# A change to a kernel

A Trainium2 kernel in raw Bass for eight cores. Each change is traced through the code before it is run; then its result is given, and at the end why.

## The inputs

The reference program's inputs, by name, type and shape, before any split over the cores:

~~~text
L0_attn_hidden_states: float32 [4, 2048, 2048]
L0_attn_Wq: float32 [2048, 2048]
L0_attn_bq: float32 [2048]
L0_attn_Wk: float32 [512, 2048]
L0_attn_bk: float32 [512]
L0_attn_Wv: float32 [512, 2048]
L0_attn_bv: float32 [512]
L0_attn_Wo: float32 [2048, 2048]
L0_ffn_down_w: float32 [2048, 1024]
L0_ffn_down_b: float32 [1024]
L0_ffn_up_w: float32 [1024, 2048]
L0_ffn_up_b: float32 [2048]
L0_ffn_router_w: float32 [2048, 8]
L0_ffn_router_b: float32 [8]
L0_ffn_shared_w1: float32 [1024, 1024]
L0_ffn_shared_b1: float32 [1024]
L0_ffn_shared_w2: float32 [1024, 1024]
L0_ffn_shared_b2: float32 [1024]
L0_ffn_core_w: float32 [2048, 2048]
L0_ffn_core_b: float32 [2048]
L0_ffn_e0_w1: float32 [1024, 1024]
L0_ffn_e0_b1: float32 [1024]
L0_ffn_e0_w2: float32 [1024, 1024]
L0_ffn_e0_b2: float32 [1024]
L0_ffn_e1_w1: float32 [1024, 2048]
L0_ffn_e1_b1: float32 [2048]
L0_ffn_e1_w2: float32 [2048, 1024]
L0_ffn_e1_b2: float32 [1024]
L0_ffn_e2_w1: float32 [1024, 3072]
L0_ffn_e2_b1: float32 [3072]
L0_ffn_e2_w2: float32 [3072, 1024]
L0_ffn_e2_b2: float32 [1024]
L0_ffn_e3_w1: float32 [1024, 4096]
L0_ffn_e3_b1: float32 [4096]
L0_ffn_e3_w2: float32 [4096, 1024]
L0_ffn_e3_b2: float32 [1024]
L0_ffn_e4_w1: float32 [1024, 1024]
L0_ffn_e4_b1: float32 [1024]
L0_ffn_e4_w2: float32 [1024, 1024]
L0_ffn_e4_b2: float32 [1024]
L0_ffn_e5_w1: float32 [1024, 2048]
L0_ffn_e5_b1: float32 [2048]
L0_ffn_e5_w2: float32 [2048, 1024]
L0_ffn_e5_b2: float32 [1024]
L0_ffn_e6_w1: float32 [1024, 3072]
L0_ffn_e6_b1: float32 [3072]
L0_ffn_e6_w2: float32 [3072, 1024]
L0_ffn_e6_b2: float32 [1024]
L0_ffn_e7_w1: float32 [1024, 4096]
L0_ffn_e7_b1: float32 [4096]
L0_ffn_e7_w2: float32 [4096, 1024]
L0_ffn_e7_b2: float32 [1024]
~~~

## The kernel

This version passes the check below.

~~~python
import numpy as np
import ml_dtypes
import concourse.bass as bass
import concourse.mybir as mybir
from concourse.bass_utils import run_bass_kernel_spmd
F32 = mybir.dt.float32
BF16 = mybir.dt.bfloat16
I32 = mybir.dt.int32
AF = mybir.ActivationFunctionType
ALU = mybir.AluOpType
AX = mybir.AxisListType
HID = 2048
T = 1024
L = 1024
NE = 8
HE = [1024, 2048, 3072, 4096, 1024, 2048, 3072, 4096]
NCH = [h // 128 for h in HE]
CH_BASE = np.cumsum([0] + NCH).tolist()
NCH_TOT = sum(NCH)
EPS_ATTN = 1e-6
EPS_LN = 1e-5
CAP = [448, 320, 256, 192, 448, 320, 256, 192]
STRIDE = 1032
GROUPS = [(e, g) for e in range(NE) for g in range(HE[e] // 1024)]
NG = len(GROUPS)
WQ0, WO0, DN0, SW1, CO0 = 2, 6, 10, 12, 13
EX0 = 17
SW2 = EX0 + 2 * NG
UP0 = SW2 + 1
NBLK = UP0 + 2
class Count:
    def __init__(self, handle):
        self.h = handle
        self.v = 0
class Lane:
    def __init__(self, count):
        self.count = count
        self.q = []
        self.seen = {}
    def after(self, *toks):
        for tok in toks:
            if tok is None:
                continue
            c, val = tok
            if self.seen.get(id(c), 0) >= val:
                continue
            self.seen[id(c)] = val
            self.q.append(lambda eng, h=c.h, val=val: eng.wait_ge(h, val))
    def do(self, fn, *toks):
        self.after(*toks)
        self.q.append(fn)
    def step(self, fn, *toks):
        self.after(*toks)
        c = self.count
        c.v += 1
        self.q.append(lambda eng, h=c.h: fn(eng).then_inc(h, 1))
        return (c, c.v)
    def dma(self, c, out, in_, *toks):
        self.after(*toks)
        c.v += 16
        self.q.append(lambda eng, h=c.h: eng.dma_start(out, in_).then_inc(h, 16))
        return (c, c.v)
    def branch(self, count):
        kept = (self.q, self.seen, self.count)
        self.q, self.seen, self.count = [], dict(self.seen), count
        return kept
    def join(self, kept, flag):
        body = self.q
        self.q, self.seen, self.count = kept
        def run_if(eng):
            reg = eng.value_load(flag)
            with eng.If(reg > 0):
                for it in body:
                    it(eng)
        self.q.append(run_if)
    def run(self, eng):
        for it in self.q:
            it(eng)
def build_nc():
    C = CAP
    nc = bass.Bass("TRN2", target_bir_lowering=False,
                   detect_race_conditions=False)
    def din(name, shape, dt=F32):
        return nc.dram_tensor(name, list(shape), dt, kind="ExternalInput")
    wts = din("wts", (NBLK, 4, 128, 2048))
    x4 = din("x4", (4, 4, 128, 2048))
    bq_t = din("bq_t", (128, 16))
    bk_b = din("bk_b", (128, 512))
    bv_b = din("bv_b", (128, 512))
    down_b_t = din("down_b_t", (128, 8))
    up_b_t = din("up_b_t", (128, 16))
    core_b_t = din("core_b_t", (128, 16))
    b1_t = din("b1_t", (128, NCH_TOT + 8))
    b2all = din("b2all", (9, L))
    rw32 = din("rw32", (128, 512))
    rb_b = din("rb_b", (128, 64))
    cst_f = din("cst_f", (128, 488))
    cst_h = din("cst_h", (128, 384), BF16)
    sel_h = din("sel_h", (48, 2048), BF16)
    out = nc.dram_tensor("out", [HID, T], F32, kind="ExternalOutput")
    xg = nc.dram_tensor("xg", [NE * STRIDE, L], BF16, kind="Internal")
    yd = nc.dram_tensor("yd", [NE * STRIDE, L], F32, kind="Internal")
    import contextlib
    stx = contextlib.ExitStack()
    def sb(name, shape, dt):
        return stx.enter_context(nc.sbuf_tensor(name, list(shape), dt))
    def cnt(name):
        return Count(stx.enter_context(nc.semaphore(name)))
    bank = [stx.enter_context(nc.psum_tensor(f"bk{i}", [128, 512], F32))
            for i in range(8)]
    bankh = [b.bitcast(BF16) for b in bank]
    rA = sb("rA", (128, 16384), F32)
    rB = sb("rB", (128, 8192), F32)
    rC = sb("rC", (128, 8192), F32)
    rD = sb("rD", (128, 4096), F32)
    rE = sb("rE", (128, 4096), F32)
    rS = sb("rS", (128, 4096), F32)
    ms = sb("ms", (128, 6144), F32)
    smx = sb("smx", (128, 528), F32)
    def hv(t):
        return t[:].bitcast(BF16)
    slot = {
        "A0": hv(rA)[:, 0:8192], "A1": hv(rA)[:, 8192:16384],
        "A2": hv(rA)[:, 16384:24576], "A3": hv(rA)[:, 24576:32768],
        "B0": hv(rB)[:, 0:8192], "B1": hv(rB)[:, 8192:16384],
        "C0": hv(rC)[:, 0:8192], "C1": hv(rC)[:, 8192:16384],
        "D": hv(rD), "E": hv(rE), "S": hv(rS),
    }
    cin = {k: [cnt(f"c{k}_{q}") for q in range(4)] for k in slot}
    bqs = sb("bqs", (128, 16), F32)
    dbs = sb("dbs", (128, 8), F32)
    ubs = sb("ubs", (128, 16), F32)
    cbs = sb("cbs", (128, 16), F32)
    bsum = sb("bsum", (128, 16), F32)
    b1s = sb("b1s", (128, NCH_TOT + 8), F32)
    rbb = sb("rbb", (128, 64), F32)
    cf = sb("cf", (128, 488), F32)
    ch = sb("ch", (128, 384), BF16)
    epsc = sb("epsc", (128, 1), F32)
    wc = sb("wc", (128, 256), BF16)
    gat = sb("gat", (128, 16), F32)
    slt = sb("slt", (128, 16), I32)
    flg = sb("flg", (128, 1), I32)
    matf = cf[:, 0:128]
    selr = cf[:, 128:136]
    w8c = cf[:, 136:200]
    nct = cf[:, 200:264]
    sbase = cf[:, 264:336]
    capc = cf[:, 336:344]
    wct = cf[:, 344:472]
    idb = ch[:, 0:128]
    trib = ch[:, 128:256]
    oneb = ch[:, 256:384]
    kvaug = hv(smx)[:, 0:520]
    ksel = hv(smx)[:, 520:776]
    rws = smx[:, 0:512]
    def msl(a, n=512):
        return ms[:, a:a + n]
    cPE, cAC, cDV, cPO = cnt("cPE"), cnt("cAC"), cnt("cDV"), cnt("cPO")
    c_ld = cnt("c_ld")
    c_zf = cnt("c_zf")
    c_sel = cnt("c_sel")
    c_rw = cnt("c_rw")
    c_xr = [cnt(f"c_xr{i}") for i in range(4)]
    c_sc = cnt("c_sc")
    c_lx = [cnt(f"c_lx{i}") for i in range(4)]
    c_ys = [cnt(f"c_ys{i}") for i in range(4)]
    c_ga = [cnt(f"c_ga{i}") for i in range(2)]
    c_rr = cnt("c_rr")
    c_out = cnt("c_out")
    pe, ac, dv, po, sp = Lane(cPE), Lane(cAC), Lane(cDV), Lane(cPO), Lane(None)
    def load(name, blk, *free):
        po.after(*free)
        return [po.dma(cin[name][q], slot[name][:, q * 2048:(q + 1) * 2048],
                       wts.ap()[blk, q]) for q in range(4)]
    bfree = [None] * 8
    def mm(o, lt, r, a, z, skip=False):
        return lambda e: e.matmul(o, lt, r, start=a, stop=z,
                                  skip_group_check=skip)
    def tp(o, i, idn):
        return lambda e: e.transpose(o, i, idn)
    def act(o, i, f, bias=None, scale=None):
        kw = {}
        if bias is not None:
            kw["bias"] = bias
        if scale is not None:
            kw["scale"] = scale
        return lambda e: e.activation(o, i, f, **kw)
    def tt(o, a, b, op):
        return lambda e: e.tensor_tensor(o, a, b, op)
    def ts(o, a, s1, s2, o1, o2=None):
        if o2 is None:
            return lambda e: e.tensor_scalar(o, a, s1, None, o1)
        return lambda e: e.tensor_scalar(o, a, s1, s2, o1, o2)
    def stt(o, a, s, b, o1, o2):
        return lambda e: e.scalar_tensor_tensor(o, a, s, b, o1, o2)
    def cp(o, i):
        return lambda e: e.tensor_copy(o, i)
    def mset(o, val):
        return lambda e: e.memset(o, val)
    wk, xb, wv = [], [[], [], [], []], []
    for q in range(4):
        cs = slice(q * 2048, (q + 1) * 2048)
        wk.append(po.dma(cin["D"][q], slot["D"][:, cs], wts.ap()[0, q]))
        xb[2].append(po.dma(cin["A2"][q], slot["A2"][:, cs], x4.ap()[2, q]))
        wv.append(po.dma(cin["E"][q], slot["E"][:, cs], wts.ap()[1, q]))
    for b in (3, 0, 1):
        for q in range(4):
            cs = slice(q * 2048, (q + 1) * 2048)
            xb[b].append(po.dma(cin[f"A{b}"][q], slot[f"A{b}"][:, cs],
                                x4.ap()[b, q]))
    bkb, bvb = msl(0), msl(512)
    for s_, d_ in [(bk_b, bkb), (bv_b, bvb), (bq_t, bqs[:]), (down_b_t, dbs[:]),
                   (up_b_t, ubs[:]), (core_b_t, cbs[:]), (b1_t, b1s[:]),
                   (rb_b, rbb[:]), (cst_f, cf[:]), (cst_h, ch[:])]:
        t_ld = sp.dma(c_ld, d_, s_.ap())
    sel = ms[0:48, 4096:5120].bitcast(BF16)
    t_sel = sp.dma(c_sel, sel, sel_h.ap())
    zy = rC[:, 0:1024]
    zt = hv(rC)[:, 0:1024]
    dv.do(mset(epsc[:, 0:1], EPS_LN))
    t_zm = dv.step(mset(zy, 0.0))
    for e in range(NE):
        for r0 in range(0, C[e], 128):
            t_zf = sp.dma(c_zf, xg.ap()[e * STRIDE + r0:e * STRIDE + r0 + 128, :],
                          zt, t_zm)
    skr = [hv(rB)[:, i * 512:(i + 1) * 512] for i in range(8)]
    vr = [hv(rB)[:, 4096 + i * 520:4096 + (i + 1) * 520] for i in range(8)]
    ones4d = hv(rB)[:, 4096:4096 + 8 * 520].rearrange(
        "p (s g c) -> p s g c", g=4, c=130)[:, :, :, 128:130]
    t_one = dv.step(mset(ones4d, 1.0))
    t1 = [msl(1024), msl(1536)]
    t2 = [msl(2048), msl(2560)]
    t3 = [msl(3072), msl(3584)]
    t_sk = [None] * 16
    t_kv = [None] * 16
    t3_tok = [None, None]
    t2_tok = [None, None]
    def kv_evict(s, kb, vb, tk, tv):
        i = s % 2
        ring_free = t_kv[s - 8] if s >= 8 else None
        dv.after(t_ld)
        a = dv.step(tt(t1[i], bank[kb][:], bkb, ALU.add), tk)
        bfree[kb] = a
        m = dv.step(ts(t2[i], t1[i], 0.0, None, ALU.min), a, t2_tok[i])
        x = ac.step(act(t3[i], t2[i], AF.Exp), m, t3_tok[i])
        t2_tok[i] = x
        vd = vr[s % 8].rearrange("p (g c) -> p g c", c=130)[:, :, 0:128]
        v = dv.step(tt(vd, bank[vb][:].rearrange("p (g c) -> p g c", c=128),
                       bvb.rearrange("p (g c) -> p g c", c=128), ALU.add),
                    tv, ring_free, t_one)
        bfree[vb] = v
        t_sk[s] = dv.step(stt(skr[s % 8], t1[i], 0.0, t3[i], ALU.max, ALU.add),
                          x)
        t3_tok[i] = t_sk[s]
    def kv_state(s):
        pe.after(t_sk[s])
        if s == 0:
            pe.after(bfree[6], bfree[7])
        for g in range(4):
            f = mm(bank[6 + g // 2][:, (g % 2) * 130:(g % 2) * 130 + 129],
                   skr[s % 8][:, g * 128:(g + 1) * 128],
                   vr[s % 8][:, g * 130:g * 130 + 129],
                   s == 0 and g % 2 == 0, s == 15, True)
            if g == 3:
                t_kv[s] = pe.step(f)
            else:
                pe.do(f)
    xs = lambda b, jc, s: slot[f"A{b}"][:, jc * 512 + s * 128:
                                        jc * 512 + s * 128 + 128]
    wkc = lambda jc: slot["D"][:, jc * 512:(jc + 1) * 512]
    wvc = lambda jc: slot["E"][:, jc * 512:(jc + 1) * 512]
    tks, tvs = [None] * 4, [None] * 4
    for q in range(4):
        for wsl, wt, b0, tt_ in ((wkc, wk, 0, tks), (wvc, wv, 4, tvs)):
            pe.after(wt[q], xb[2][q])
            for s in range(4):
                for jc in range(4 * q, 4 * q + 4):
                    f = mm(bank[b0 + s][:], xs(2, jc, s), wsl(jc),
                           jc == 0, jc == 15)
                    if jc == 15:
                        tt_[s] = pe.step(f)
                    else:
                        pe.do(f)
    t_x2done = tvs[3]
    for s in range(4):
        kv_evict(s, s, 4 + s, tks[s], tvs[s])
    kv_next = 0
    t_x3done = None
    for n, b in enumerate((3, 0, 1)):
        pe.after(*xb[b])
        for s4 in range(4):
            s = 4 + 4 * n + s4
            kb = 2 * (s % 3)
            toks = []
            for wsl, bi in ((wkc, kb), (wvc, kb + 1)):
                pe.after(bfree[bi])
                for jc in range(16):
                    f = mm(bank[bi][:], xs(b, jc, s4), wsl(jc), jc == 0, jc == 15)
                    if jc == 15:
                        toks.append(pe.step(f))
                    else:
                        pe.do(f)
            kv_evict(s, kb, kb + 1, toks[0], toks[1])
            while kv_next <= s - 3:
                kv_state(kv_next)
                kv_next += 1
            if s == 7:
                t_x3done = toks[1]
    t_kvw = toks[1]
    sp.after(t_x2done)
    for e in range(NE):
        for r0 in range(C[e], STRIDE, 128):
            m = min(128, STRIDE - r0)
            t_zf = sp.dma(c_zf, yd.ap()[e * STRIDE + r0:e * STRIDE + r0 + m, :],
                          zy[0:m, :])
    QS = ["S", "A2", "A3", "C1"]
    wq = [None] * 4
    wq[0] = load("S", WQ0)
    wq[3] = load("C1", WQ0 + 3)
    wq[1] = load("A2", WQ0 + 1, t_x2done)
    wq[2] = load("A3", WQ0 + 2, t_x3done)
    OS = ["D", "E", "S", "B0"]
    wo = [None] * 4
    wo[0] = load("D", WO0, t_kvw)
    wo[1] = load("E", WO0 + 1, t_kvw)
    sq = lambda th, h: slot[f"B{th}"][:, h * 512:(h + 1) * 512]
    at = lambda th, h: slot[f"C{th}"][:, h * 512:(h + 1) * 512]
    rdn = [ms[0:48, 5120:5376].bitcast(BF16), ms[0:48, 5376:5632].bitcast(BF16)]
    rcp = ms[0:16, 5632:6144]
    bcs = [msl(0), msl(512)]
    dv.do(mset(ms[0:48, 5120:5632], 0.0))
    t_sq = [[None] * 16, [None] * 16]
    t_rd = [None, None]
    t_bcs = [None, None]
    t_ksel = None
    def kv_finish():
        for g in range(4):
            c = dv.step(cp(kvaug[:, g * 130:g * 130 + 129],
                           bank[6 + g // 2][:, (g % 2) * 130:(g % 2) * 130 + 129]),
                        t_kv[15])
        z = dv.step(mset(ksel, 0.0))
        bfree[6] = bfree[7] = c
        dv.after(z, c)
        for h in range(16):
            g = h // 4
            k = dv.step(cp(ksel[:, 17 * h:17 * h + 1],
                           kvaug[:, g * 130 + 128:g * 130 + 129]))
        return k
    def den_mm(th, h):
        pe.after(t_sq[th][h], t_ksel)
        if h == 0:
            pe.after(bfree[6 + th])
        f = mm(bank[6 + th][0:16, :], ksel[:, h * 16:h * 16 + 16], sq(th, h),
               h == 0, h == 15)
        return pe.step(f)
    def rden(th, tok):
        a = dv.step(ts(rcp, bank[6 + th][0:16, :], EPS_ATTN, None, ALU.add), tok)
        bfree[6 + th] = a
        b = dv.step(lambda e: e.reciprocal(rcp, rcp), a)
        c = dv.step(cp(rdn[th][0:16, :], rcp), b)
        t_rd[th] = dv.step(tt(rdn[th][32:48, :], rcp, rdn[th][0:16, :],
                              ALU.subtract), c)
    def attn_head(th, h):
        b = pe.step(mm(bank[5][:], sel[:, h * 128:(h + 1) * 128], rdn[th],
                       True, True), t_rd[th], t_sel, bfree[5])
        n = pe.step(mm(bank[4][:], kvaug[:, (h // 4) * 130:(h // 4) * 130 + 128],
                       sq(th, h), True, True), bfree[4])
        c = ac.step(act(bcs[h % 2], bank[5][:], AF.Copy), b, t_bcs[h % 2])
        bfree[5] = c
        t = dv.step(tt(at(th, h), bank[4][:], bcs[h % 2], ALU.mult), n, c, t_zf,
                    q_last[3])
        bfree[4] = t_bcs[h % 2] = t
        return n, t
    t_at = [[None] * 16, [None] * 16]
    t1_tok = [None, None]
    q_last = [None] * 4
    nq = 0
    for th in range(2):
        for f_ in range(16):
            bi = nq % 3
            i = nq % 2
            blk = f_ // 4
            pe.after(bfree[bi], wq[blk][f_ % 4], *xb[th])
            for jc in range(16):
                f = mm(bank[bi][:],
                       slot[QS[blk]][:, (f_ % 4) * 2048 + jc * 128:
                                     (f_ % 4) * 2048 + jc * 128 + 128],
                       slot[f"A{th}"][:, jc * 512:(jc + 1) * 512],
                       jc == 0, jc == 15)
                if jc == 15:
                    tq = pe.step(f)
                else:
                    pe.do(f)
            if th == 1 and f_ % 4 == 3:
                q_last[blk] = tq
            if th == 0 and f_ == 0:
                while kv_next < 16:
                    kv_state(kv_next)
                    kv_next += 1
                t_ksel = kv_finish()
            r = ac.step(act(t1[i], bank[bi][:], AF.Relu, bias=bqs[:, f_:f_ + 1]),
                        tq, t1_tok[i], t3_tok[i])
            m = dv.step(ts(t2[i], bank[bi][:], bqs[:, f_:f_ + 1], 0.0, ALU.add,
                           ALU.min), r, t2_tok[i])
            bfree[bi] = m
            x = ac.step(act(t3[i], t2[i], AF.Exp), m, t3_tok[i])
            t2_tok[i] = x
            ring_free = t_kv[15]
            t_sq[th][f_] = dv.step(tt(sq(th, f_), t1[i], t3[i], ALU.add), x,
                                   ring_free)
            t1_tok[i] = t3_tok[i] = t_sq[th][f_]
            nq += 1
            if f_ >= 2:
                td = den_mm(th, f_ - 2)
            if th == 1 and f_ >= 1:
                t_at[0][f_ - 1] = attn_head(0, f_ - 1)
        if th == 0:
            pend = [14, 15]
            for h in pend:
                td = den_mm(0, h)
            rden(0, td)
    t_at[0][15] = attn_head(0, 15)
    for h in (14, 15):
        td = den_mm(1, h)
    rden(1, td)
    t_qdone = tq
    wo[2] = load("S", WO0 + 2, q_last[0])
    wo[3] = load("B0", WO0 + 3, t_at[0][15][0], t_kv[15])
    y1 = lambda th, oc: rA[:, th * 8192 + oc * 512:th * 8192 + oc * 512 + 512]
    x2b = lambda th, oc: slot[f"B{1 - th}"][:, oc * 512:(oc + 1) * 512]
    gx2 = lambda th, oc: slot[f"C{th}"][:, oc * 512:(oc + 1) * 512]
    xr = [[rA[:, 12288 + i * 512:12288 + (i + 1) * 512] for i in range(4)],
          [msl(1024 + i * 512) for i in range(4)]]
    S1 = [rA[:, 14336:14848], msl(4096)]
    S2 = [rA[:, 14848:15360], msl(4608)]
    sqt = [msl(3072), msl(3584)]
    mean, rstd = msl(0), msl(512)
    tmp = [msl(5120), msl(5632)]
    t_sqt = [t3_tok[0], t3_tok[1]]
    t_xr = [None] * 4
    t_stat = [None, None]
    t_x2 = [[None] * 16, [None] * 16]
    t_x2b = [[None] * 16, [None] * 16]
    t_gx2 = [[None] * 16, [None] * 16]
    t_tmp = [None, None]
    t_mr = None
    wo_done = [[None] * 4, [None] * 4]
    def ln_stats(s1, s2, toks, after_mean):
        a = pe.step(mm(bank[6][:], matf, s1, True, True), bfree[6], *toks)
        b = pe.step(mm(bank[7][:], matf, s2, True, True), bfree[7])
        c = dv.step(cp(mean, bank[6][:]), a, after_mean)
        d = dv.step(tt(rstd, mean, mean, ALU.mult), c)
        e = dv.step(tt(rstd, bank[7][:], rstd, ALU.subtract), b, d)
        bfree[6], bfree[7] = c, e
        f = ac.step(act(rstd, rstd, AF.Sqrt, bias=epsc[:, 0:1]), e)
        return dv.step(lambda en: en.reciprocal(rstd, rstd), f), b
    def ln1_tile(th, oc):
        i = oc % 2
        a = dv.step(tt(tmp[i], y1(th, oc), mean, ALU.subtract), t_stat[th],
                    t_tmp[i])
        b = dv.step(tt(y1(th, oc), tmp[i], rstd, ALU.mult), a)
        t_tmp[i] = b
        t_x2[th][oc] = b
        t_x2b[th][oc] = ac.step(act(x2b(th, oc), y1(th, oc), AF.Copy), b,
                                wo_done[1][3] if th == 1 else t_at[1][15][0])
        t_gx2[th][oc] = ac.step(act(gx2(th, oc), y1(th, oc), AF.Gelu),
                                wo_done[th][3])
    nw = 0
    ys2 = [None, None]
    for th in range(2):
        for oc in range(16):
            bi = nw % 3
            blk = oc // 4
            i = oc % 2
            rb = oc % 4
            xtok = sp.dma(c_xr[rb], xr[th][rb],
                          x4.ap()[th, oc // 4, :, (oc % 4) * 512:(oc % 4) * 512 + 512],
                          t_xr[rb], q_last[2] if th == 0 else None,
                          t1_tok[0], t1_tok[1], t2_tok[0], t2_tok[1])
            pe.after(bfree[bi], wo[blk][oc % 4])
            for fc in range(16):
                if oc == 0:
                    pe.after(t_at[th][fc][1])
                f = mm(bank[bi][:],
                       slot[OS[blk]][:, (oc % 4) * 2048 + fc * 128:
                                     (oc % 4) * 2048 + fc * 128 + 128],
                       at(th, fc), fc == 0, fc == 15)
                if fc == 15:
                    tw = pe.step(f)
                else:
                    pe.do(f)
            if oc % 4 == 3:
                wo_done[th][blk] = tw
            ty = dv.step(tt(y1(th, oc), bank[bi][:], xr[th][rb], ALU.add), tw, xtok)
            bfree[bi] = t_xr[rb] = ty
            tq2 = ac.step(act(sqt[i], y1(th, oc), AF.Square), ty, t_sqt[i])
            if oc == 0:
                q0 = tq2
            elif oc == 1:
                s1t = dv.step(tt(S1[th], y1(th, 0), y1(th, 1), ALU.add), ty)
                s2t = dv.step(tt(S2[th], sqt[0], sqt[1], ALU.add), q0, tq2)
                t_sqt = [s2t, s2t]
            else:
                s1t = dv.step(tt(S1[th], S1[th], y1(th, oc), ALU.add), ty, s1t)
                s2t = dv.step(tt(S2[th], S2[th], sqt[i], ALU.add), tq2, s2t)
                t_sqt[i] = s2t
            nw += 1
            if th == 0:
                t_at[1][oc] = attn_head(1, oc)
            elif oc == 0:
                t_stat[0], _ = ln_stats(S1[0], S2[0], ys2[0], t_at[1][15][1])
            else:
                ln1_tile(0, oc - 1)
        ys2[th] = (s1t, s2t)
    ln1_tile(0, 15)
    dn = [load("D", DN0, wo_done[1][0]), load("E", DN0 + 1, wo_done[1][1])]
    t_rw = sp.dma(c_rw, rws, rw32.ap(), t_at[1][15][0])
    lgt = [msl(1024), msl(1536)]
    t_lg = [None, None]
    t_lgm = [None] * 8
    def router(th):
        pe.after(bfree[5], t_rw)
        for jc in range(16):
            q = jc % 4
            f = mm(bank[5][32 * q:32 * q + 32, :], rws[:, jc * 32:(jc + 1) * 32],
                   y1(th, jc), jc < 4, jc >= 12)
            pe.after(t_x2[th][jc])
            tr = pe.step(f)
        t_lg[th] = dv.step(cp(lgt[th], bank[5][:]), tr)
        bfree[5] = t_lg[th]
    def logits(th):
        if th == 0:
            pe.after(bfree[4])
        for k in range(4):
            ti = 4 * th + k
            t_lgm[ti] = pe.step(mm(bank[4][:, ti * 8:(ti + 1) * 8],
                                   lgt[th][:, k * 128:(k + 1) * 128], selr,
                                   ti == 0, ti == 7, True), t_lg[th])
    gT = lambda th, lc: slot["S"][:, th * 4096 + lc * 512:
                                  th * 4096 + (lc + 1) * 512]
    t_gT = [[None] * 8, [None] * 8]
    dn_last = [None, None]
    nd = 0
    def down_tile(th, lc):
        nonlocal nd
        bi = nd % 3
        blk = lc // 4
        pe.after(bfree[bi], dn[blk][lc % 4])
        for jc in range(16):
            pe.after(t_x2b[th][jc])
            f = mm(bank[bi][:],
                   slot["DE"[blk]][:, (lc % 4) * 2048 + jc * 128:
                                   (lc % 4) * 2048 + jc * 128 + 128],
                   x2b(th, jc), jc == 0, jc == 15)
            if jc == 15:
                td = pe.step(f)
            else:
                pe.do(f)
        dn_last[blk] = td
        t_gT[th][lc] = ac.step(act(gT(th, lc), bank[bi][:], AF.Gelu,
                                   bias=dbs[:, lc:lc + 1]), td,
                               wo_done[1][2])
        bfree[bi] = t_gT[th][lc]
        nd += 1
        return td
    grow = lambda ti: hv(ms)[:, ti * 1024:(ti + 1) * 1024]
    t_gr = [None] * 8
    def grow_tile(ti):
        th, k = ti // 4, ti % 4
        bi = 6 + ti % 2
        pe.after(bfree[bi])
        for lc in range(8):
            t = pe.step(tp(bankh[bi][:, lc * 128:(lc + 1) * 128],
                           gT(th, lc)[:, k * 128:(k + 1) * 128], idb),
                        t_gT[th][lc])
        t_gr[ti] = dv.step(cp(grow(ti), bankh[bi][:]), t, t_lgm[7],
                           t_tmp[0], t_tmp[1])
        bfree[bi] = t_gr[ti]
    router(0)
    for lc in range(2):
        down_tile(0, lc)
    t_stat[1], _ = ln_stats(S1[1], S2[1], ys2[1], t_tmp[1])
    for oc in range(16):
        ln1_tile(1, oc)
    logits(0)
    for lc in range(2, 8):
        t_d0 = down_tile(0, lc)
    router(1)
    sw1 = load("B1", SW1, t_d0)
    down_tile(1, 4)
    logits(1)
    for lc in (5, 6, 7):
        down_tile(1, lc)
    co = [None] * 4
    co[0] = load("E", CO0, dn_last[1])
    def r3(a):
        return a.rearrange("p (t e) -> p t e", e=8)
    def rt(i):
        return ms[:, 5120 + i * 64:5184 + i * 64]
    def bc(a):
        return a.unsqueeze(2).to_broadcast((128, 8, 8))
    lg, e1, mk1, lg2, mk2, wk_, pr, Mf = [rt(i) for i in range(8)]
    sl = ms[:, 5632:5704]
    m1 = ms[:, 5704:5712]
    m2 = ms[:, 5712:5720]
    mx = ms[:, 5720:5728]
    sm = ms[:, 5728:5736]
    p1 = ms[:, 5736:5744]
    t_e = ms[:, 5744:5752]
    sf = ms[:, 5752:5768]
    ov = ms[:, 5768:5776]
    ovm = ms[:, 5776:5777]
    M9 = ms[:, 5780:5816].bitcast(BF16)
    cM = ms[:, 5816:5852].bitcast(BF16)
    cMf = ms[:, 5860:5932]
    def d1(fn, *toks):
        nonlocal t_r
        t_r = dv.step(fn, t_r, *toks)
        return t_r
    t_r = None
    def red(o, a, op):
        return lambda e: e.tensor_reduce(o, r3(a), AX.X, op)
    def routing():
        nonlocal t_r
        d1(tt(lg, bank[4][:, 0:64], rbb[:], ALU.add), t_lgm[7], t_tmp[0], t_tmp[1])
        bfree[4] = t_r
        d1(tt(lg, lg, nct, ALU.add))
        d1(red(m1, lg, ALU.max))
        d1(tt(r3(e1), r3(lg), bc(m1), ALU.is_ge))
        d1(tt(wk_, e1, w8c, ALU.mult))
        d1(red(mx, wk_, ALU.max))
        d1(tt(r3(mk1), r3(wk_), bc(mx), ALU.is_equal))
        d1(stt(lg2, mk1, -1e30, lg, ALU.mult, ALU.add))
        d1(red(m2, lg2, ALU.max))
        d1(tt(r3(e1), r3(lg2), bc(m2), ALU.is_ge))
        d1(tt(wk_, e1, w8c, ALU.mult))
        d1(red(mx, wk_, ALU.max))
        d1(tt(r3(mk2), r3(wk_), bc(mx), ALU.is_equal))
        d1(tt(r3(pr), r3(lg), bc(m1), ALU.subtract))
        x = ac.step(act(pr, pr, AF.Exp), t_r)
        a = dv.step(tt(t_e, m2, m1, ALU.subtract))
        x2 = ac.step(act(t_e, t_e, AF.Exp), a)
        d1(tt(Mf, mk1, mk2, ALU.add))
        d1(mset(cMf, 0.0))
        for t in range(1, 9):
            d1(tt(cMf[:, t * 8:t * 8 + 8], cMf[:, t * 8 - 8:t * 8],
                  Mf[:, t * 8 - 8:t * 8], ALU.add))
        d1(cp(cM, cMf))
        d1(mset(M9, 0.0))
        tm = d1(cp(M9[:, 0:64], Mf))
        pe.do(mm(bank[3][:, 0:72], oneb, cM, True, False), tm, bfree[3])
        tr = pe.step(mm(bank[3][:, 0:72], trib, M9, False, True))
        d1(red(sm, pr, ALU.add), x)
        d1(lambda e: e.reciprocal(sm, sm))
        d1(tt(p1, t_e, sm, ALU.mult), x2)
        d1(tt(p1, p1, sm, ALU.subtract))
        x3 = ac.step(act(t_e, p1, AF.Exp), t_r)
        d1(tt(sl, bank[3][:, 0:72], sbase, ALU.add), tr)
        d1(tt(ov, bank[3][:, 64:72], capc, ALU.subtract))
        bfree[3] = t_r
        d1(tt(wk_, mk1, sl[:, 0:64], ALU.mult))
        d1(red(sf[:, 0:8], wk_, ALU.add))
        d1(tt(wk_, mk2, sl[:, 0:64], ALU.mult))
        d1(red(sf[:, 8:16], wk_, ALU.add))
        t_sl = d1(cp(slt[:], sf))
        d1(lambda e: e.tensor_reduce(ovm, ov, AX.X, ALU.max))
        d1(ts(ovm, ovm, 0.0, None, ALU.max))
        t_fl = d1(cp(flg[:], ovm))
        d1(ts(sm, t_e, 1.0, None, ALU.add), x3)
        d1(lambda e: e.reciprocal(sm, sm))
        g0 = gat[:, 0:8]
        g1 = gat[:, 8:16]
        d1(ts(g0, sm, 10.0, None, ALU.mult))
        d1(tt(g1, g0, t_e, ALU.mult))
        d1(tt(r3(e1), r3(mk1), bc(g0), ALU.mult))
        d1(tt(r3(wk_), r3(mk2), bc(g1), ALU.mult))
        d1(tt(e1, e1, wk_, ALU.add))
        wc3 = wc[:].rearrange("p (t k) -> p t k", k=32)
        d1(cp(wc3[:, :, 8:24], wct.rearrange("p (t k) -> p t k", k=16)))
        t_wc = d1(ts(wc3[:, :, 0:8], r3(e1), -1.0, 10.0, ALU.mult, ALU.add))
        return t_sl, t_fl, t_wc
    for ti in range(4):
        grow_tile(ti)
    t_sl, t_fl, t_wc = routing()
    for lc in range(4):
        t_d1 = down_tile(1, lc)
    co[1] = load("D", CO0 + 1, dn_last[0])
    Us = lambda th, hc: slot["B0"][:, th * 4096 + hc * 512:
                                   th * 4096 + (hc + 1) * 512]
    t_Us = [[None] * 8, [None] * 8]
    nsh = 0
    for hc in range(8):
        for th in range(2):
            bi = nsh % 3
            pe.after(bfree[bi], sw1[hc // 2])
            for lc in range(8):
                f = mm(bank[bi][:],
                       slot["B1"][:, (hc // 2) * 2048 + lc * 256 + (hc % 2) * 128:
                                  (hc // 2) * 2048 + lc * 256 + (hc % 2) * 128 + 128],
                       gT(th, lc), lc == 0, lc == 7)
                pe.after(t_gT[th][lc])
                if lc == 7:
                    tz = pe.step(f)
                else:
                    pe.do(f)
            t_Us[th][hc] = ac.step(act(Us(th, hc), bank[bi][:], AF.Gelu,
                                       bias=b1s[:, NCH_TOT + hc:NCH_TOT + hc + 1]),
                                   tz, t_d1)
            bfree[bi] = t_Us[th][hc]
            nsh += 1
        if hc in (1, 3, 5, 7):
            grow_tile(4 + hc // 2)
    t_sh1 = tz
    for ti in range(8):
        for k in range(2):
            po.after(t_gr[ti], t_sl, t_zf)
            c_sc.v += 16
            def scat(e, ti=ti, k=k):
                return e.indirect_dma_start(
                    xg.ap(), bass.IndirectOffsetOnAxis(
                        ap=slt[:, k * 8 + ti:k * 8 + ti + 1], axis=0),
                    grow(ti), None).then_inc(c_sc.h, 16)
            po.do(scat)
    t_sc = (c_sc, c_sc.v)
    CS = ["E", "D", "B1", "E"]
    co[2] = load("B1", CO0 + 2, t_sh1)
    t_yc = [[None] * 16, [None] * 16]
    co_last = [None] * 4
    nco = 0
    for oc in range(16):
        blk = oc // 4
        for th in range(2):
            bi = nco % 3
            pe.after(bfree[bi], co[blk][oc % 4])
            for jc in range(16):
                pe.after(t_gx2[th][jc])
                f = mm(bank[bi][:],
                       slot[CS[blk]][:, (oc % 4) * 2048 + jc * 128:
                                     (oc % 4) * 2048 + jc * 128 + 128],
                       gx2(th, jc), jc == 0, jc == 15)
                if jc == 15:
                    tc = pe.step(f)
                else:
                    pe.do(f)
            t_yc[th][oc] = dv.step(tt(y1(th, oc), y1(th, oc), bank[bi][:],
                                      ALU.add), tc, t_x2b[th][oc], t_gx2[th][oc])
            bfree[bi] = t_yc[th][oc]
            nco += 1
        if oc % 4 == 3:
            co_last[blk] = tc
        if oc == 3:
            co[3] = load("E", CO0 + 3, co_last[0])
    RING = ["B1", "E", "C0", "C1"]
    ring_free = [co_last[2], co_last[3], co_last[3], co_last[3]]
    order = [(0, 0)]
    for g in range(1, NG):
        order += [(g, 0), (g - 1, 1)]
    order.append((NG - 1, 1))
    wex = {}
    npos = 0
    def next_load(blk):
        nonlocal npos
        s = npos % 4
        npos += 1
        return s, load(RING[s], blk, ring_free[s])
    landing = [hv(ms)[:, 8192 + i * 1024:8192 + (i + 1) * 1024] for i in range(4)]
    Yacc = [msl(i * 1024, 1024) for i in range(4)]
    XgT = lambda b, lc, n: slot["S"][:, b * 4096 + lc * 512:b * 4096 + lc * 512 + n]
    Ub = lambda b, hc, a, n: slot["D"][:, b * 4096 + hc * 512 + a:
                                       b * 4096 + hc * 512 + a + n]
    def tiles(e):
        return [(r0, min(128, C[e] - r0)) for r0 in range(0, C[e], 128)]
    nland = 0
    t_land = [t_r, t_r, t_r, t_r]
    land_of = {}
    def xg_load(e):
        nonlocal nland
        for r0, m in tiles(e):
            i = nland % 4
            nland += 1
            tok = sp.dma(c_lx[i], landing[i][0:m, :],
                         xg.ap()[e * STRIDE + r0:e * STRIDE + r0 + m, :],
                         t_sc, t_land[i])
            land_of[(e, r0)] = (i, tok)
            t_land[i] = None
            xg_tr_plan.setdefault(e, []).append((r0, m, i, tok))
    xg_tr_plan = {}
    xgt_free = [t_sh1, t_sh1]
    t_xgt = {}
    ntr = 0
    def xg_transpose(e, last_gr):
        nonlocal ntr
        b = e % 2
        toks = []
        for r0, m, i, tok in xg_tr_plan[e]:
            bi = 6 + ntr % 2
            ntr += 1
            pe.after(bfree[bi], tok)
            for lc in range(8):
                t = pe.step(tp(bankh[bi][:, lc * 128:lc * 128 + m],
                               landing[i][0:m, lc * 128:(lc + 1) * 128],
                               idb[0:m, 0:m]))
            t_land[i] = t
            dst = slot["S"][:, b * 4096:(b + 1) * 4096].rearrange(
                "p (l n) -> p l n", n=512)[:, :, r0:r0 + m]
            src = bankh[bi].rearrange("p (l n) -> p l n", n=128)[:, :, 0:m]
            c = dv.step(cp(dst, src), t, xgt_free[b], *last_gr)
            bfree[bi] = c
            toks.append(c)
        t_xgt[e] = toks
    u_free = [co_last[1], co_last[1]]
    t_U = {}
    nz = 0
    nm = 0
    def gemm1(gi):
        nonlocal nz
        e, g = GROUPS[gi]
        s, ck = wex[(gi, 0)]
        for hc in range(8):
            bi = nz % 3
            nz += 1
            pe.after(bfree[bi], ck[hc // 2], *t_xgt[e])
            for lc in range(8):
                a = (hc // 2) * 2048 + lc * 256 + (hc % 2) * 128
                f = mm(bank[bi][:, 0:C[e]], slot[RING[s]][:, a:a + 128],
                       XgT(e % 2, lc, C[e]), lc == 0, lc == 7)
                if lc == 7:
                    tz = pe.step(f)
                else:
                    pe.do(f)
            col = CH_BASE[e] + g * 8 + hc
            t_U[(gi, hc)] = ac.step(act(Ub(gi % 2, hc, 0, C[e]),
                                        bank[bi][:, 0:C[e]], AF.Gelu,
                                        bias=b1s[:, col:col + 1]),
                                    tz, u_free[gi % 2])
            bfree[bi] = t_U[(gi, hc)]
        ring_free[s] = tz
        if g == HE[e] // 1024 - 1:
            xgt_free[e % 2] = tz
    t_ydma = [t_sc, t_sc, t_sc, t_sc]
    ytile = {}
    ny = 0
    t_y = {}
    def gemm2(gi):
        nonlocal nm, ny
        e, g = GROUPS[gi]
        last = g == HE[e] // 1024 - 1
        s, ck = wex[(gi, 1)]
        if g == 0:
            for r0, m in tiles(e):
                ytile[(e, r0)] = ny % 4
                ny += 1
        for lh in range(2):
            for r0, m in tiles(e):
                bi = 3 + nm % 3
                nm += 1
                yb = ytile[(e, r0)]
                pe.after(bfree[bi], ck[2 * lh], ck[2 * lh + 1])
                for hc in range(8):
                    a = (2 * lh + hc // 4) * 2048 + (hc % 4) * 512
                    pe.after(t_U[(gi, hc)])
                    f = mm(bank[bi][0:m, :], Ub(gi % 2, hc, r0, m),
                           slot[RING[s]][:, a:a + 512], hc == 0, hc == 7)
                    if hc == 7:
                        tm = pe.step(f)
                    else:
                        pe.do(f)
                dst = Yacc[yb][0:m, lh * 512:(lh + 1) * 512]
                if g == 0:
                    t = dv.step(cp(dst, bank[bi][0:m, :]), tm, t_ydma[yb])
                else:
                    t = dv.step(tt(dst, dst, bank[bi][0:m, :], ALU.add), tm,
                                t_y[(yb, lh)])
                bfree[bi] = t
                t_y[(yb, lh)] = t
        ring_free[s] = tm
        u_free[gi % 2] = tm
        return last
    def y_store(e):
        for r0, m in tiles(e):
            yb = ytile[(e, r0)]
            t_ydma[yb] = sp.dma(c_ys[yb],
                                yd.ap()[e * STRIDE + r0:e * STRIDE + r0 + m, :],
                                Yacc[yb][0:m, :], t_y[(yb, 0)], t_y[(yb, 1)])
    xg_load(0)
    xg_transpose(0, ())
    xg_load(1)
    for idx, (gi, kind) in enumerate(order):
        blk = EX0 + 2 * gi + kind
        wex[(gi, kind)] = next_load(blk)
        e, g = GROUPS[gi]
        ng = HE[e] // 1024
        if kind == 0:
            gemm1(gi)
            if g == ng - 1 and e + 1 < NE:
                xg_transpose(e + 1, ())
                if e + 2 < NE:
                    xg_load(e + 2)
        else:
            if gemm2(gi):
                y_store(e)
    t_lastmm = u_free[(NG - 1) % 2]
    sw2s, sw2 = next_load(SW2)
    up0s, up0 = next_load(UP0)
    up1s, up1 = next_load(UP0 + 1)
    t_yall = list(t_ydma)
    fPE, fAC, fDV = cnt("fPE"), cnt("fAC"), cnt("fDV")
    f_w = [cnt(f"f_w{q}") for q in range(4)]
    f_x = [cnt(f"f_x{i}") for i in range(4)]
    f_y = [cnt(f"f_y{i}") for i in range(4)]
    for ln in (pe, ac, dv, po, sp):
        ln.after(t_fl, t_zf)
    kept = [ln.branch(c) for ln, c in ((pe, fPE), (ac, fAC), (dv, fDV),
                                       (po, None), (sp, None))]
    def beyond():
        fb = list(bfree)
        w_free = t_lastmm
        xt_free = None
        uf = None
        yf = list(t_yall)
        lf = list(t_land)
        nzz = 0
        def fload(blk):
            po.after(w_free)
            return [po.dma(f_w[q], slot["C1"][:, q * 2048:(q + 1) * 2048],
                           wts.ap()[blk, q]) for q in range(4)]
        for e in range(NE):
            for c0 in range(C[e], STRIDE, 512):
                n = min(512, STRIDE - c0)
                tl = [(r, min(128, n - r)) for r in range(0, n, 128)]
                xt = []
                for i, (r, m) in enumerate(tl):
                    row = e * STRIDE + c0 + r
                    tok = sp.dma(f_x[i], landing[i][0:m, :],
                                 xg.ap()[row:row + m, :], lf[i])
                    bi = 6 + i % 2
                    pe.after(fb[bi], tok)
                    for lc in range(8):
                        t = pe.step(tp(bankh[bi][:, lc * 128:lc * 128 + m],
                                       landing[i][0:m, lc * 128:(lc + 1) * 128],
                                       idb[0:m, 0:m]))
                    lf[i] = t
                    dst = slot["S"][:, 0:4096].rearrange(
                        "p (l n) -> p l n", n=512)[:, :, r:r + m]
                    src = bankh[bi].rearrange("p (l n) -> p l n", n=128)[:, :, 0:m]
                    fb[bi] = dv.step(cp(dst, src), t, xt_free, t_lastmm)
                    xt.append(fb[bi])
                ya = {}
                for g in range(HE[e] // 1024):
                    gi = GROUPS.index((e, g))
                    ck = fload(EX0 + 2 * gi)
                    us = []
                    for hc in range(8):
                        bi = nzz % 3
                        nzz += 1
                        pe.after(fb[bi], ck[hc // 2], *xt)
                        for lc in range(8):
                            a = (hc // 2) * 2048 + lc * 256 + (hc % 2) * 128
                            f = mm(bank[bi][:, 0:n], slot["C1"][:, a:a + 128],
                                   XgT(0, lc, n), lc == 0, lc == 7)
                            if lc == 7:
                                w_free = pe.step(f)
                            else:
                                pe.do(f)
                        col = CH_BASE[e] + g * 8 + hc
                        u = ac.step(act(Ub(0, hc, 0, n), bank[bi][:, 0:n], AF.Gelu,
                                        bias=b1s[:, col:col + 1]), w_free, uf,
                                    t_lastmm)
                        fb[bi] = u
                        us.append(u)
                    xt_free = w_free
                    ck = fload(EX0 + 2 * gi + 1)
                    for lh in range(2):
                        for i, (r, m) in enumerate(tl):
                            bi = 3 + nzz % 3
                            nzz += 1
                            pe.after(fb[bi], ck[2 * lh], ck[2 * lh + 1], *us)
                            for hc in range(8):
                                a = (2 * lh + hc // 4) * 2048 + (hc % 4) * 512
                                f = mm(bank[bi][0:m, :], Ub(0, hc, r, m),
                                       slot["C1"][:, a:a + 512], hc == 0, hc == 7)
                                if hc == 7:
                                    w_free = pe.step(f)
                                else:
                                    pe.do(f)
                            dst = Yacc[i][0:m, lh * 512:(lh + 1) * 512]
                            if g == 0:
                                t = dv.step(cp(dst, bank[bi][0:m, :]), w_free, yf[i])
                            else:
                                t = dv.step(tt(dst, dst, bank[bi][0:m, :], ALU.add),
                                            w_free, ya[(i, lh)])
                            fb[bi] = t
                            ya[(i, lh)] = t
                    uf = w_free
                for i, (r, m) in enumerate(tl):
                    row = e * STRIDE + c0 + r
                    yf[i] = sp.dma(f_y[i], yd.ap()[row:row + m, :],
                                   Yacc[i][0:m, :], ya[(i, 0)], ya[(i, 1)])
        for ln in (pe, dv, po, ac):
            ln.after(*yf)
            ln.after(*[t for t in fb if t is not None and t[0] in (fDV, fAC)])
    beyond()
    for ln, k in zip((pe, ac, dv, po, sp), kept):
        ln.join(k, flg[0:1, 0:1])
    Rr = slot["C1"][:, 0:1024]
    coef = slot["C1"][0:17, 1024:2048]
    gb = [[rS[:, i * 2048:i * 2048 + 1024], rS[:, i * 2048 + 1024:i * 2048 + 2048]]
          for i in range(2)]
    t_R1 = po.dma(c_rr, Rr[8:17, :], b2all.ap(), t_lastmm)
    phr = yd.ap().rearrange("(e s) l -> e s l", s=STRIDE)[:, 0, :]
    po.after(*t_yall)
    t_R = po.dma(c_rr, Rr[0:8, :], phr)
    pe.after(t_wc, bfree[7])
    for ti in range(8):
        t = pe.step(tp(bankh[7][0:32, ti * 128:(ti + 1) * 128],
                       wc[:, ti * 32:(ti + 1) * 32], idb))
    t_co = dv.step(cp(coef, bankh[7][0:17, :]), t, t_lastmm)
    bfree[7] = t_co
    accb = [hv(ms)[:, 8192 + i * 1024:8192 + (i + 1) * 1024] for i in range(4)]
    t_acc = [None] * 8
    gb_free = [xgt_free[0], xgt_free[0]]
    accb_free = [t_land[i] for i in range(4)]
    def combine(ti):
        b = ti % 2
        po.after(gb_free[b], xgt_free[1], *t_yall)
        for k in range(2):
            c_ga[b].v += 16
            def gath(e, k=k):
                return e.indirect_dma_start(
                    gb[b][k], None, yd.ap(), bass.IndirectOffsetOnAxis(
                        ap=slt[:, k * 8 + ti:k * 8 + ti + 1], axis=0)
                ).then_inc(c_ga[b].h, 16)
            po.do(gath)
        tg = (c_ga[b], c_ga[b].v)
        a = ac.step(act(gb[b][0], gb[b][0], AF.Copy, scale=gat[:, ti:ti + 1]), tg)
        t_acc[ti] = dv.step(stt(accb[ti % 4], gb[b][1], gat[:, 8 + ti:9 + ti],
                                gb[b][0], ALU.mult, ALU.add), a, tg,
                            accb_free[ti % 4])
        gb_free[b] = t_acc[ti]
    moeT = lambda th, lc: slot["D"][:, th * 4096 + lc * 512:
                                    th * 4096 + (lc + 1) * 512]
    t_mo = [[None] * 8, [None] * 8]
    for ti in range(4):
        combine(ti)
    for th in range(2):
        for lc in range(8):
            pe.after(bfree[lc], sw2[lc // 2])
            for hc in range(8):
                a = (lc // 2) * 2048 + hc * 256 + (lc % 2) * 128
                pe.do(mm(bank[lc][:], slot[RING[sw2s]][:, a:a + 128], Us(th, hc),
                         hc == 0, False), t_Us[th][hc])
        pe.after(t_R, t_R1, t_co)
        for lc in range(8):
            pe.do(mm(bank[lc][:], Rr[0:17, lc * 128:(lc + 1) * 128],
                     coef[:, th * 512:(th + 1) * 512], False, False))
        for k in range(4):
            ti = 4 * th + k
            pe.after(t_acc[ti])
            for lc in range(8):
                f = mm(bank[lc][:, k * 128:(k + 1) * 128],
                       accb[k][:, lc * 128:(lc + 1) * 128], idb, False, k == 3)
                if k < 3 and lc < 7:
                    pe.do(f)
                    continue
                t = pe.step(f)
                if lc == 7:
                    accb_free[k] = t
                if k == 3:
                    if lc % 2 == 0:
                        bfree[lc] = ac.step(act(moeT(th, lc), bank[lc][:], AF.Copy,
                                                scale=0.1), t, t_lastmm)
                    else:
                        bfree[lc] = dv.step(ts(moeT(th, lc), bank[lc][:], 0.1, None,
                                               ALU.mult), t, t_lastmm)
                    t_mo[th][lc] = bfree[lc]
        if th == 0:
            for ti in range(4, 8):
                combine(ti)
    t_sh2 = t
    S1 = [msl(0), msl(512)]
    S2 = [msl(1024), msl(1536)]
    sqt = [msl(2048), msl(2560)]
    mean, rstd = msl(3072), msl(3584)
    tmp4 = [rB[:, i * 512:(i + 1) * 512] for i in range(8)]
    t_bs = dv.step(tt(bsum[:], ubs[:], cbs[:], ALU.add))
    t_sqt = [None, None]
    t_tm = [t_sh2] * 8
    ls = [None, None]
    t_stat = [None, None]
    def ln2_tile(th, oc):
        i = (th * 16 + oc) % 8
        a = po.step(tt(tmp4[i], y1(th, oc), mean, ALU.subtract), t_stat[th], t_tm[i])
        b = dv.step(tt(y1(th, oc), tmp4[i], rstd, ALU.mult), a)
        t_tm[i] = b
        sp.dma(c_out, out.ap()[oc * 128:(oc + 1) * 128, th * 512:(th + 1) * 512],
               y1(th, oc), b)
        return b
    ups = [(up0s, up0), (up1s, up1)]
    nu = 0
    dv.after(*t_yall)
    ac.after(*t_yall)
    po.after(*t_yall)
    for th in range(2):
        for oc in range(16):
            bi = nu % 5
            i = oc % 2
            s, ck = ups[oc // 8]
            pe.after(bfree[bi], ck[(oc % 8) // 2])
            for lc in range(8):
                a = ((oc % 8) // 2) * 2048 + lc * 256 + (oc % 2) * 128
                f = mm(bank[bi][:], slot[RING[s]][:, a:a + 128], moeT(th, lc),
                       lc == 0, lc == 7)
                pe.after(t_mo[th][lc])
                if lc == 7:
                    tu = pe.step(f)
                else:
                    pe.do(f)
            ty = dv.step(stt(y1(th, oc), bank[bi][:], bsum[:, oc:oc + 1],
                             y1(th, oc), ALU.add, ALU.add), tu, t_bs, t_yc[th][oc])
            bfree[bi] = ty
            tq2 = ac.step(act(sqt[i], y1(th, oc), AF.Square), ty, t_sqt[i])
            if oc == 0:
                q0 = tq2
            elif oc == 1:
                s1t = dv.step(tt(S1[th], y1(th, 0), y1(th, 1), ALU.add), ty)
                s2t = po.step(tt(S2[th], sqt[0], sqt[1], ALU.add), q0, tq2)
                t_sqt = [s2t, s2t]
            else:
                s1t = dv.step(tt(S1[th], S1[th], y1(th, oc), ALU.add), ty, s1t)
                s2t = po.step(tt(S2[th], S2[th], sqt[i], ALU.add), tq2, s2t)
                t_sqt[i] = s2t
            nu += 1
            if th == 1:
                if oc == 0:
                    t_stat[0], _ = ln_stats(S1[0], S2[0], ls[0], None)
                else:
                    tl_ = ln2_tile(0, oc - 1)
        ls[th] = (s1t, s2t)
    tl_ = ln2_tile(0, 15)
    t_stat[1], _ = ln_stats(S1[1], S2[1], ls[1], tl_)
    for oc in range(16):
        ln2_tile(1, oc)
    sp.after((c_out, c_out.v))
    with nc.Block("all") as blk:
        @blk.tensor
        def _(e):
            pe.run(e)
        @blk.scalar
        def _(e):
            ac.run(e)
        @blk.vector
        def _(e):
            dv.run(e)
        @blk.gpsimd
        def _(e):
            po.run(e)
        @blk.sync
        def _(e):
            sp.run(e)
    stx.close()
    nc.finalize()
    return nc
def _cols(m, k0, k, c0, n, cc):
    a = m[k0:k0 + k, c0:c0 + n].reshape(k // 128, 128, n // cc, cc)
    return a.transpose(2, 1, 0, 3).reshape(4, 128, 2048)
def _stage_weights(inp):
    f = np.ascontiguousarray
    g = lambda n: inp["L0_ffn_" + n]
    w = np.empty((NBLK, 4, 128, 2048), np.float32)
    for i, n in enumerate(("Wk", "Wv")):
        a = inp["L0_attn_" + n].T.reshape(4, 4, 128, 512)
        w[i] = a.transpose(0, 2, 1, 3).reshape(4, 128, 2048)
    wq, wo = inp["L0_attn_Wq"].T, inp["L0_attn_Wo"].T
    for i in range(4):
        w[WQ0 + i] = _cols(wq, 0, 2048, i * 512, 512, 128)
        w[WO0 + i] = _cols(wo, 0, 2048, i * 512, 512, 128)
        w[CO0 + i] = _cols(g("core_w"), 0, 2048, i * 512, 512, 128)
    for i in range(2):
        w[DN0 + i] = _cols(g("down_w"), 0, 2048, i * 512, 512, 128)
        w[UP0 + i] = _cols(g("up_w"), 0, 1024, i * 1024, 1024, 256)
    w[SW1] = _cols(g("shared_w1"), 0, 1024, 0, 1024, 256)
    w[SW2] = _cols(g("shared_w2"), 0, 1024, 0, 1024, 256)
    for i, (e, gr) in enumerate(GROUPS):
        w[EX0 + 2 * i] = _cols(g(f"e{e}_w1"), 0, 1024, gr * 1024, 1024, 256)
        a = g(f"e{e}_w2")[gr * 1024:(gr + 1) * 1024].reshape(2, 4, 128, 2, 512)
        w[EX0 + 2 * i + 1] = a.transpose(3, 0, 2, 1, 4).reshape(4, 128, 2048)
    m = {"wts": w}
    col = lambda a: f(a.reshape(-1, 128).T)
    m["bq_t"] = col(inp["L0_attn_bq"])
    m["bk_b"] = f(np.broadcast_to(inp["L0_attn_bk"], (128, 512)))
    m["bv_b"] = f(np.broadcast_to(inp["L0_attn_bv"], (128, 512)))
    m["down_b_t"] = col(g("down_b"))
    m["up_b_t"] = col(g("up_b"))
    m["core_b_t"] = col(g("core_b"))
    m["b1_t"] = f(np.concatenate([col(g(f"e{e}_b1")) for e in range(NE)]
                                 + [col(g("shared_b1"))], axis=1))
    m["b2all"] = f(np.stack([g(f"e{e}_b2") for e in range(NE)] + [g("shared_b2")]))
    rw = np.zeros((128, 16, 32), np.float32)
    rw[:, :, 0:8] = g("router_w").reshape(16, 128, 8).transpose(1, 0, 2)
    m["rw32"] = rw.reshape(128, 512)
    m["rb_b"] = f(np.broadcast_to(np.tile(g("router_b"), 8), (128, 64)))
    cost = np.array([2 * 1024 * h for h in HE], np.float32) * np.float32(1e-7)
    cf = np.zeros((128, 488), np.float32)
    cf[:, 0:128] = 1.0 / 2048
    for q in range(4):
        for e in range(8):
            cf[32 * q + e, 128 + e] = 1.0
    cf[:, 136:200] = np.tile(8.0 - np.arange(8), 8)
    cf[:, 200:264] = np.tile(-cost, 8)
    cf[:, 264:336] = np.tile(np.arange(8) * STRIDE + 1.0, 9)
    cf[:, 336:344] = np.array(CAP) - 1.0
    cf[:, 344:472] = np.tile(np.r_[np.full(8, 10.0), 1.0, np.zeros(7)], 8)
    m["cst_f"] = cf
    h = np.zeros((128, 384), np.float32)
    h[:, 0:128] = np.eye(128)
    h[:, 128:256] = np.triu(np.ones((128, 128)), 1)
    h[:, 256:384] = 1.0
    m["cst_h"] = h.astype(ml_dtypes.bfloat16)
    s = np.zeros((48, 16, 128), np.float32)
    for i in range(16):
        s[i, i, :] = 1.0
        s[32 + i, i, :] = 1.0
    m["sel_h"] = s.reshape(48, 2048).astype(ml_dtypes.bfloat16)
    return m
def kernel(**inputs):
    x = np.asarray(inputs["L0_attn_hidden_states"], dtype=np.float32)
    wmap = _stage_weights({k: np.asarray(v, dtype=np.float32)
                           for k, v in inputs.items()
                           if k != "L0_attn_hidden_states"})
    nc = build_nc()
    in_maps = []
    for c in range(8):
        b, half = c // 2, c % 2
        xt = x[b].T.reshape(4, 4, 128, 4, 512).transpose(3, 0, 2, 1, 4)
        if half:
            xt = xt[[2, 3, 0, 1]]
        im = dict(wmap)
        im["x4"] = np.ascontiguousarray(xt).reshape(4, 4, 128, 2048)
        in_maps.append(im)
    res = run_bass_kernel_spmd(nc, in_maps, core_ids=list(range(8)))
    y = np.empty((4, 2048, 2048), dtype=np.float32)
    for c in range(8):
        b, half = c // 2, c % 2
        y[b, half * 1024:(half + 1) * 1024, :] = res.results[c]["out"].T
    return y
~~~

## The check

Each version is built for the chip and then run in the instruction-level simulator with its race detector on. The run must end, and the outputs must be finite and agree with the reference within bounds. A version can fail by a data race, a semaphore race, a deadlock, NaN or inf, wrong values, a read of memory that it has not written, or a refusal by the build. The simulator fills memory that was never written with NaN and refuses most reads of bytes that still belong to an earlier tile.

## Change 1, to the kernel above

~~~diff
--- before.py
+++ after.py
@@ -314,6 +314,8 @@
             m = min(128, STRIDE - r0)
             t_zf = sp.dma(c_zf, yd.ap()[e * STRIDE + r0:e * STRIDE + r0 + m, :],
                           zy[0:m, :])
+            t_zf = sp.dma(c_zf, xg.ap()[e * STRIDE + r0:e * STRIDE + r0 + m, :],
+                          zt[0:m, :])
     QS = ["S", "A2", "A3", "C1"]
     wq = [None] * 4
     wq[0] = load("S", WQ0)
~~~

### Trace

1. The diff has one hunk, in the yd tail-fill loop.
   - Each trip adds an sp DMA of `zt[0:m, :]` to `xg` rows `e*STRIDE+r0` to `e*STRIDE+r0+m`, counted on `c_zf`, and rebinds `t_zf`.
   - It touches DRAM `xg`, SBUF `rC` (through `zt`) and semaphore `c_zf`. No PSUM bank or allocation changes.

2. Shapes and bounds. `zt = hv(rC)[:, 0:1024]` is bf16, and `xg` is bf16 with L = 1024, so both sides are [m, 1024] with no cast, and sp may issue the copy. For e=0, C=448, r0 runs 448, 576, 704, 832, 960 with m = 128 four times, then 72, ending at row 1032. For e=3, C=192, r0 runs 192 to 960 with the last m = 72. For e=7 the final row is 7*1032+1032 = 8256 = NE*STRIDE. All accesses are in bounds.

3. Are the source bytes written and still zero? `t_zm = dv.step(mset(zy, 0.0))` clears fp32 columns 0:1024 of `rC`; `zt` is the first 512 of them. The sp lane has already waited on `t_zm` for the first fill. The next writer of that region is `at(0, h)` in C0, and `attn_head` passes `t_zf` to its dv step. That name is read when the call is traced, after the loop, so it holds the final value. `wq[3] = load("C1", ...)` writes fp32 columns 4096 and up, disjoint. The source closes.

4. Semaphore values. The first loop issues 4+3+2+2 = 11 DMAs for four experts, 22 in all, value 352. The yd tails number 5+6+7+7 = 25 per four, 50 in all, value 1152. The new ones add 50, giving 1952. Every wait on `c_zf` uses the final total, so none can be met by a partial mix of increments. The waits in `attn_head`, `scat` and `ln.after(t_fl, t_zf)` all follow the new maximum. The Trainium skill does not say what a semaphore's ceiling is.

5. Is there a cycle? The sp lane waits only `t_x2done`, a PE step that depends on weight and x loads. No added DMA waits on `t_zf`, and the dv wait for it in `attn_head` comes later. No cycle appears.

6. Do the new writes meet the scatter or later reads? `po.after(t_gr[ti], t_sl, t_zf)` precedes each scatter, so all zero writes land first. `xg_load` waits `t_sc`, which covers all scatters. Those pairs are ordered.

7. Do the new writes meet the first xg fill? That loop is `for r0 in range(0, C[e], 128)` and writes a full `r0:r0 + 128`, without clipping to C[e]. For e=0, r0 = 0, 128, 256, 384, so the last DMA writes rows 384 to 511. The new loop's first DMA for e=0 writes rows 448 to 575. Rows 448 to 511 are written by both.
   - e=1, C=320: first fill reaches 384, new fill starts at 320: 64 rows shared.
   - e=2, C=256: first fill stops at 256, no overlap.
   - e=3, C=192: first fill covers 128 to 255, new fill starts at 192: 64 rows shared.
   - e=4, 5, 7 repeat the overlaps; e=6 has none.

8. Does anything order the two writers? Both are issued from sp. Between them stands `sp.after(t_x2done)`, where `t_x2done = tvs[3]`. That PE step waited on `wt[q]` and `xb[2][q]`, loads on the gpsimd queue with their own `cin` counters, and never on `c_zf`. The new DMA's lane has no wait for the first fill's final value 352; the first waits on `c_zf` are after both. The Trainium skill's page "DMA: Bandwidth & Descriptors" says two DMAs through the same queue are not ordered in their writes, and only the completion semaphore orders them. The long gap before `t_x2done` makes completion likely in time, but it is no dependency. This is an unordered write-after-write in DRAM.

9. Does the old yd fill share the fault? Its rows start at C[e], and `y_store` writes only up to C[e] through `min(128, C[e] - r0)`, so that pair is disjoint. The overlap comes only from the unclipped xg fill. Both writers carry zero, so values would be right whichever lands last; the fault is the race itself.

10. Weighing. Bounds, source lifetime, final waits and scatter ordering close. The open item is the overlap at rows 448 to 511 of expert 0, and similar rows of experts 1, 3, 4, 5 and 7, with no completion wait between writers. No numeric fault precedes it. The forecast is a reported data race on `xg`; the remaining doubt is whether the detector counts two DMAs of one issuing queue as ordered.

Verdict before the run: it fails with a data race (chance of passing: 27 in 100).

### Result

The version failed with a data race.

~~~text
RaceCondition: Single-core race (core 0)
WRITE(xg) without proper synchronization with prior op WRITE(xg) that updates c_zf to 64, but this WRITE only waited on c_zf >= 0. Both are SDMA packets (numbered per (queue, engine) ring, over the whole run, in the order their producers registered them): prior is packets on HWDGE queue of SP (qSPDynamicHW) engines 0,1,2,3,4,5,6,7,8,9,10,11,12,13,14,15 (#14 on engine 0); current is packets on HWDGE queue of SP (qSPDynamicHW) engines 0,1,2,3,4,5,6,7,8,9,10,11,12,13,14,15 (#34 on engine 0): the two DMAs spray these bytes over their engines differently (or the simulator does not know which engine [cut]
Prior Instruction I-17137 :  SP DMACopy out=[dt.bfloat16@xg_set+393216:[[1024, 128], [1, 1024]]] in=[dt.bfloat16@rC_set:[[16384, 128], [1, 1024]]] queue=qSPDynamicHW mode=Copy oob_is_err=True cce_op=AluOpType.bypass single_packet=False ant_dge_precooked=True  update:S[c_zf]+=16
Current Instruction I-17158 :  SP DMACopy out=[dt.bfloat16@xg_set+458752:[[1024, 128], [1, 1024]]] in=[dt.bfloat16@rC_set:[[16384, 128], [1, 1024]]] queue=qSPDynamicHW mode=Copy oob_is_err=True cce_op=AluOpType.bypass single_packet=False ant_dge_precooked=True  update:S[c_zf]+=16
~~~

## Trying a fix

Steps 7 and 8 found this. Offset 393216 is row 384 of xg, expert 0's fourth fill (c_zf to 64); offset 458752 is row 448, its first tail fill. Clipping the first fill at C[e] removes every shared row and needs no wait.

~~~diff
--- before.py
+++ after.py
@@ -223,6 +223,7 @@
     for e in range(NE):
         for r0 in range(0, C[e], 128):
-            t_zf = sp.dma(c_zf, xg.ap()[e * STRIDE + r0:e * STRIDE + r0 + 128, :],
-                          zt, t_zm)
+            m = min(128, C[e] - r0)
+            t_zf = sp.dma(c_zf, xg.ap()[e * STRIDE + r0:e * STRIDE + r0 + m, :],
+                          zt[0:m, :], t_zm)
     skr = [hv(rB)[:, i * 512:(i + 1) * 512] for i in range(8)]
     vr = [hv(rB)[:, 4096 + i * 520:4096 + (i + 1) * 520] for i in range(8)]
~~~

The first fill now ends at row C[e], where the tail fill begins, so no row of xg is written by both, for any expert. The DMA count is unchanged, and c_zf still ends at 1952, which every wait asks for. Clipped pieces have 64 rows. Scatters wait for the full count. The remaining risk is a second fault that this early race hid; none appears in the waits on zt or xg. Chance of passing: 93 in 100.

The patched version passed the check.

The pass confirms that the clipped first fill and the added tail fill no longer conflict, and that no other fault in this check was hidden behind them. The patch cures the fault: no row of `xg` is zeroed twice, the change keeps its tail fill whole, and no wait was added. The patched version was not run on a chip. The code shows no other fill that overruns its bound.

## Why change 1 failed

The rule that decides is on the Trainium skill's page "DMA: Bandwidth & Descriptors": two DMAs on one queue are not ordered in their writes, and only a completion semaphore orders them. In the original kernel the tail loop did not write `xg`, so the first fill's overrun met no second fill, and the scatters waited for `t_zf`.

By the code, both writers carry zeros from the same `zt`, and later users wait for the full `c_zf` total, so a chip would probably end with the right bytes. That is not run.

The trace in hindsight. The forecast was right. Step 7 decided it by finding the shared rows, and step 8 by finding that no wait on `c_zf` stands between their two writers; both hold. The recount agrees: 22 first-fill DMAs give 352, 50 tails give 1152, 50 added give 1952, and experts 0, 1, 3, 4, 5 and 7 overlap by 64 rows. Step 10's doubt, whether one issuing queue counts as ordered, is settled for this pair: the detector does not count it as ordered, and the message gives as grounds that the bytes spray differently or that the engine is not known. Step 9's claim that the yd fill is disjoint from `y_store` fits the pass of the patched version, which leaves both alone.

To carry over. When a new DMA writes next to an earlier one, work out the rows that each really writes, with any overrun of the last block. Where a row is written by both, look for a wait on the first DMA's completion semaphore that comes before the second, since one queue does not order their writes.
